# Weight load and fp16 high/low split in smaller pieces during the recurrence: high halves on the scalar engine, own buffer for the modulation weights, and retimed gate and row work on the vector engine

A Trainium2 kernel in raw Bass, reviewed for correctness before it was run.

## The reference

~~~python
import numpy as np
import jax
import jax.numpy as jnp
def _softmax(x, axis=-1):
    return jax.nn.softmax(x, axis=axis)
def _gelu(x):
    return jax.nn.gelu(x, approximate=True)
def _silu(x):
    return jax.nn.silu(x)
def _sigmoid(x):
    return jax.nn.sigmoid(x)
def _layernorm(x, axis=-1, eps=1e-05):
    m = jnp.mean(x, axis=axis, keepdims=True)
    v = jnp.var(x, axis=axis, keepdims=True)
    return (x - m) / jnp.sqrt(v + eps)
def _scatter_add(tgt, idx, src, axis=0):
    return tgt.at[idx].add(src)
def _segment_sum(src, seg, n):
    return jax.ops.segment_sum(src, seg, n)
kernel_name = 'mk_cond_resid_d2_seqx_r8_5a005d'
def setup_inputs(seed: int=0):
    np.random.seed(seed)
    _w = jnp.asarray
    def _rec_inputs():
        import jax
        import jax.numpy as jnp
        _rk = jax.random.key(seed)
        x = -1.394e-06 + 0.9999 * jax.random.normal(jax.random.fold_in(_rk, 1), (16, 128, 256), jnp.float32)
        _lenS = 128 - jax.random.randint(jax.random.fold_in(_rk, 7), (16,), 0, max(1, 128 // 4) + 1, jnp.int32)
        _lenS2 = 128 - jax.random.randint(jax.random.fold_in(_rk, 8), (16,), 0, max(1, 128 // 4) + 1, jnp.int32)
        cond_2048 = -0.00499425 + 1.0058 * jax.random.normal(jax.random.fold_in(_rk, 11), (16, 256), jnp.float32)
        return (x, cond_2048)
    x, cond_2048 = _rec_inputs()
    def _L0_cond_setup():
        import jax, jax.numpy as jnp
        import numpy as np
        B, T, D = (16, 128, 256)
        key = jax.random.key(seed)
        k0, k1, k2, k3 = jax.random.split(key, 4)
        scale = 1.0 / np.sqrt(D)
        return {'initial_state': jax.random.normal(k0, (B, D), jnp.float32), 'inputs': jax.random.normal(k1, (B, T, D), jnp.float32), 'W_ih': jax.random.normal(k2, (D, 3 * D), jnp.float32) * scale, 'W_hh': jax.random.normal(k3, (D, 3 * D), jnp.float32) * scale, 'b_ih': jnp.zeros((3 * D,), jnp.float32), 'b_hh': jnp.zeros((3 * D,), jnp.float32)}
    _L0_cond_all = _L0_cond_setup()
    _L0_cond_in = {k: v for k, v in _L0_cond_all.items() if k in ('W_ih', 'W_hh', 'b_ih', 'b_hh')}
    del _L0_cond_all
    def _L1_cond_setup():
        import jax, jax.numpy as jnp
        import numpy as np
        DIM = 256
        H = 16
        DH = 128
        INNER = H * DH
        MLP = 4 * DIM
        B, T = (2, 256)
        EPS = 1e-06
        def _ln(x):
            mu = jnp.mean(x, axis=-1, keepdims=True)
            var = jnp.var(x, axis=-1, keepdims=True)
            return (x - mu) * jax.lax.rsqrt(var + EPS)
        key = jax.random.key(seed)
        ks = jax.random.split(key, 12)
        s = 0.02
        return {'x': jax.random.normal(ks[0], (B, T, DIM), jnp.float32), 'timestep_embed': jax.random.normal(ks[1], (B, DIM), jnp.float32), 'ada_w': jax.random.normal(ks[2], (DIM, 6 * DIM), jnp.float32) * s, 'ada_b': jnp.zeros((6 * DIM,), jnp.float32), 'qkv_w': jax.random.normal(ks[3], (DIM, 3 * INNER), jnp.float32) * s, 'qkv_b': jnp.zeros((3 * INNER,), jnp.float32), 'out_w': jax.random.normal(ks[4], (INNER, DIM), jnp.float32) * s, 'out_b': jnp.zeros((DIM,), jnp.float32), 'ffn_w1': jax.random.normal(ks[5], (DIM, MLP), jnp.float32) * s, 'ffn_b1': jnp.zeros((MLP,), jnp.float32), 'ffn_w2': jax.random.normal(ks[6], (MLP, DIM), jnp.float32) * s, 'ffn_b2': jnp.zeros((DIM,), jnp.float32)}
    _L1_cond_all = _L1_cond_setup()
    _L1_cond_in = {k: v for k, v in _L1_cond_all.items() if k in ('ada_w', 'ada_b', 'qkv_w', 'qkv_b', 'out_w', 'out_b', 'ffn_w1', 'ffn_b1', 'ffn_w2', 'ffn_b2')}
    del _L1_cond_all
    return {'x': x, 'cond_2048': cond_2048, 'L0_cond_W_ih': _L0_cond_in['W_ih'], 'L0_cond_W_hh': _L0_cond_in['W_hh'], 'L0_cond_b_ih': _L0_cond_in['b_ih'], 'L0_cond_b_hh': _L0_cond_in['b_hh'], 'L1_cond_ada_w': _L1_cond_in['ada_w'], 'L1_cond_ada_b': _L1_cond_in['ada_b'], 'L1_cond_qkv_w': _L1_cond_in['qkv_w'], 'L1_cond_qkv_b': _L1_cond_in['qkv_b'], 'L1_cond_out_w': _L1_cond_in['out_w'], 'L1_cond_out_b': _L1_cond_in['out_b'], 'L1_cond_ffn_w1': _L1_cond_in['ffn_w1'], 'L1_cond_ffn_b1': _L1_cond_in['ffn_b1'], 'L1_cond_ffn_w2': _L1_cond_in['ffn_w2'], 'L1_cond_ffn_b2': _L1_cond_in['ffn_b2']}
def reference(x, cond_2048, L0_cond_W_ih, L0_cond_W_hh, L0_cond_b_ih, L0_cond_b_hh, L1_cond_ada_w, L1_cond_ada_b, L1_cond_qkv_w, L1_cond_qkv_b, L1_cond_out_w, L1_cond_out_b, L1_cond_ffn_w1, L1_cond_ffn_b1, L1_cond_ffn_w2, L1_cond_ffn_b2):
    import jax
    import jax.numpy as jnp
    def _L0_cond_ref(initial_state, inputs, W_ih, W_hh, b_ih, b_hh):
        import jax, jax.numpy as jnp
        import numpy as np
        B, T, D = (16, 128, 256)
        def cell(h, x):
            gi = x @ W_ih + b_ih
            gh = h @ W_hh + b_hh
            i_r, i_z, i_n = jnp.split(gi, 3, axis=-1)
            h_r, h_z, h_n = jnp.split(gh, 3, axis=-1)
            r = jax.nn.sigmoid(i_r + h_r)
            z = jax.nn.sigmoid(i_z + h_z)
            n = jnp.tanh(i_n + r * h_n)
            h_new = (1.0 - z) * n + z * h
            return (h_new, h_new)
        xs = jnp.swapaxes(inputs, 0, 1)
        _, hs = jax.lax.scan(cell, initial_state, xs)
        return jnp.swapaxes(hs, 0, 1)
    def _L1_cond_ref(x, timestep_embed, ada_w, ada_b, qkv_w, qkv_b, out_w, out_b, ffn_w1, ffn_b1, ffn_w2, ffn_b2):
        import jax, jax.numpy as jnp
        import numpy as np
        DIM = 256
        H = 16
        DH = 128
        INNER = H * DH
        MLP = 4 * DIM
        B, T = (2, 256)
        EPS = 1e-06
        def _ln(x):
            mu = jnp.mean(x, axis=-1, keepdims=True)
            var = jnp.var(x, axis=-1, keepdims=True)
            return (x - mu) * jax.lax.rsqrt(var + EPS)
        Bc, Tc, D = x.shape
        ada = (timestep_embed @ ada_w + ada_b)[:, None, :]
        shift1, scale1, gate1, shift2, scale2, gate2 = jnp.split(ada, 6, axis=-1)
        x1 = _ln(x) * (1.0 + scale1) + shift1
        qkv = (x1 @ qkv_w + qkv_b).reshape(Bc, Tc, 3, H, DH)
        q, k, v = (qkv[:, :, 0], qkv[:, :, 1], qkv[:, :, 2])
        scale = DH ** (-0.5)
        attn = jnp.einsum('bthd,bshd->bhts', q, k) * scale
        attn = jax.nn.softmax(attn, axis=-1)
        attn_out = jnp.einsum('bhts,bshd->bthd', attn, v).reshape(Bc, Tc, INNER)
        attn_out = attn_out @ out_w + out_b
        x = x + gate1 * attn_out
        x2 = _ln(x) * (1.0 + scale2) + shift2
        h = jax.nn.gelu(x2 @ ffn_w1 + ffn_b1, approximate=False)
        x = x + gate2 * (h @ ffn_w2 + ffn_b2)
        return x
    x = x + _L0_cond_ref(cond_2048, x, L0_cond_W_ih, L0_cond_W_hh, L0_cond_b_ih, L0_cond_b_hh)
    x = x + _L1_cond_ref(x, cond_2048, L1_cond_ada_w, L1_cond_ada_b, L1_cond_qkv_w, L1_cond_qkv_b, L1_cond_out_w, L1_cond_out_b, L1_cond_ffn_w1, L1_cond_ffn_b1, L1_cond_ffn_w2, L1_cond_ffn_b2)
    return x
_drawn_inputs = setup_inputs
def setup_inputs(seed=0):
    import zlib
    import numpy as np
    out = dict(_drawn_inputs(seed))
    spreads = {'L0_cond_b_ih': (0.0, 0.1),
     'L0_cond_b_hh': (0.0, 0.1),
     'L1_cond_ada_b': (0.0, 0.684),
     'L1_cond_qkv_b': (0.0, 0.519),
     'L1_cond_out_b': (0.0, 0.538),
     'L1_cond_ffn_b1': (0.0, 0.8),
     'L1_cond_ffn_b2': (0.0, 0.493)}
    factors = {'L1_cond_qkv_w': 3.415, 'L1_cond_ffn_w1': 3.03, 'L1_cond_ffn_w2': 2.818}
    for name, (base, spread) in spreads.items():
        noise = np.random.default_rng([zlib.crc32(name.encode()), seed]).standard_normal(out[name].shape)
        drawn = base * np.exp(spread * noise) if base else spread * noise
        out[name] = jnp.asarray(drawn.astype(out[name].dtype))
    for name, factor in factors.items():
        out[name] = (out[name] * factor).astype(out[name].dtype)
    return out
~~~

## The kernel before

This version passed the check below.

Parts that the change does not touch are left out, as marked.

~~~python
import concourse.bass as bass
from concourse import mybir
from contextlib import ExitStack
P = 128
B, T, D = 16, 128, 256
KD = D // P
GATES = 3 * D
GM = GATES // P
H, DH = 16, 128
INNER = H * DH
MLP = 4 * D
FM = MLP // P
ADA = 6 * D // P
QUAD = 4
NG = B // QUAD
N = QUAD * T
BS = 8
NBL = T // BS
GB = KD * B
assert BS * B == P
EPS = 1e-6
SCALE = DH ** -0.5
CH = 2048
EARLY = 4
BI, BH, BA, BQ = 0, GM, 2 * GM, 2 * GM + ADA
BO = BQ + 3 * H
B1 = BO + KD
B2 = B1 + FM
NB = B2 + KD
SH1, SC1, G1, SH2, SC2, G2 = (i * KD for i in range(6))
def build(nc, x, cond, W_ih, W_hh, b_ih, b_hh, ada_w, ada_b, qkv_w, qkv_b, out_w, out_b,
          f1_w, f1_b, f2_w, f2_b, out):
    f32, f16 = mybir.dt.float32, mybir.dt.float16
    ALU, ACT, AX = mybir.AluOpType, mybir.ActivationFunctionType, mybir.AxisListType
    ctx = ExitStack()
    with ctx:
        def sb(name, shape, dt=f32, scope=ctx):
            return scope.enter_context(nc.sbuf_tensor(name, shape, dt))
        def sem(name):
            return ctx.enter_context(nc.semaphore(name))
        ident = sb("ident", [P, P])
        ident16 = sb("ident16", [P, P], f16)
        w_hi = sb("w_hi", [P, 10 * CH], f16)
        w_lo = sb("w_lo", [P, 10 * CH], f16)
        bT = sb("bT", [P, NB])
        ada = sb("ada", [P, ADA, B])
        gbo = sb("gbo", [P, KD, B])
        gb2 = sb("gb2", [P, KD, B])
        xr = sb("xr", [P, KD, B, T])
        y_hi = sb("y_hi", [P, KD, B, T], f16)
        y_lo = sb("y_lo", [P, KD, B, T], f16)
        nhalf = sb("nhalf", [P, 8])
        gru = ExitStack()
        stage = sb("stage", [P, 2, CH], f32, gru)
        wg32 = sb("wg32", [P, 2, KD, GATES], f32, gru)
        adaw = stage[:, :, :].rearrange("p s c -> p (s c)")[:, 0:KD * 6 * D].rearrange("p (k c) -> p k c", k=KD)
        brow = sb("brow", [NB, P], f32, gru)
        crow = sb("crow", [B, D], f32, gru)
        whh_hi = sb("whh_hi", [P, KD, GATES], f16, gru)
        whh_lo = sb("whh_lo", [P, KD, GATES], f16, gru)
        wih_hi = sb("wih_hi", [P, KD, GATES], f16, gru)
        wih_lo = sb("wih_lo", [P, KD, GATES], f16, gru)
        bx32 = sb("bx32", [P, BS * GM * B], f32, gru)
        bx_hi = sb("bx_hi", [P, BS * GM * B], f16, gru)
        bx_lo = sb("bx_lo", [P, BS * GM * B], f16, gru)
        bx = sb("bx", [P, GM], f32, gru)
        bn32 = sb("bn32", [P, 2, BS, KD, B], f32, gru)
        condT = sb("condT", [P, KD, B], f32, gru)
        xin = sb("xin", [P, D], f32, gru)
        x32 = sb("x32", [P, 2, KD, P], f32, gru)
        xb_hi = sb("xb_hi", [P, KD, P], f16, gru)
        xb_lo = sb("xb_lo", [P, KD, P], f16, gru)
        grz = [sb(f"grz{i}", [P, 2, BS, 2 * GB], f16, gru) for i in (0, 1)]
        gnb = [sb(f"gnb{i}", [P, 2, BS, GB, 2], f16, gru) for i in (0, 1)]
        hs = sb("hs", [P, 2, BS, GB, 2], f32, gru)
        h_hi = sb("h_hi", [P, GB, 2], f16, gru)
        h_lo = sb("h_lo", [P, GB], f16, gru)
        zr = sb("zr", [P, GB, 2], f32, gru)
        zz = sb("zz", [P, GB, 2], f32, gru)
# ... lines 80 to 104 left out
        qT_lo = sb("qT_lo", [P, N], f16)
        kT_hi = sb("kT_hi", [P, N], f16)
        kT_lo = sb("kT_lo", [P, N], f16)
        v_hi = sb("v_hi", [P, 2, N], f16)
        v_lo = sb("v_lo", [P, 2, N], f16)
        pT_hi = sb("pT_hi", [P, N], f16)
        pT_lo = sb("pT_lo", [P, N], f16)
        aT_hi = sb("aT_hi", [P, N], f16)
        aT_lo = sb("aT_lo", [P, N], f16)
        prob = sb("prob", [P, QUAD, T])
        pn = sb("pn", [P, 2, QUAD, T])
        mx = sb("mx", [P, QUAD])
        nmx = sb("nmx", [P, QUAD])
        den = sb("den", [P, QUAD])
        rden = sb("rden", [P, QUAD])
        gated = sb("gated", [P, KD, QUAD, T])
        hf = sb("hf", [P, 2, N])
        hid_hi = sb("hid_hi", [P, 2, N], f16)
        hid_lo = sb("hid_lo", [P, 2, N], f16)
        yT = sb("yT", [P, KD, QUAD, T])
        ynat = sb("ynat", [P, 2, D])
        bank = [ctx.enter_context(nc.psum_tensor(f"bank{i}", [P, 512], f32)) for i in range(8)]
        wq_hi = w_hi[:, 0:6 * CH].rearrange("p (k c) -> p k c", k=KD)
        wq_lo = w_lo[:, 0:6 * CH].rearrange("p (k c) -> p k c", k=KD)
        wo_hi = w_hi[:, 6 * CH:8 * CH]
        wo_lo = w_lo[:, 6 * CH:8 * CH]
        w1_hi = w_hi[:, 8 * CH:9 * CH].rearrange("p (k c) -> p k c", k=KD)
        w1_lo = w_lo[:, 8 * CH:9 * CH].rearrange("p (k c) -> p k c", k=KD)
        w2_hi = w_hi[:, 9 * CH:10 * CH].rearrange("p (m c) -> p m c", m=FM)
        w2_lo = w_lo[:, 9 * CH:10 * CH].rearrange("p (m c) -> p m c", m=FM)
        def sems(names):
            return [sem(n) for n in names.split()]
        stage_in = sems("stage_in0 stage_in1")
        (rows_in, gatew_in, x_in, adaw_in, ident0, ident_ok, const_ok, small_T, small_sb, cond_ok, zeros_ok,
         wg_hi, wg_lo, ada_mm, ada_add, ada_ok, bx_a, bx_b, bx_c, bx_ok, bn_a, bn_ok, chunk_hi, chunk_lo) = sems(
             "rows_in gatew_in x_in adaw_in ident0 ident_ok const_ok small_T small_sb cond_ok zeros_ok "
             "wg_hi wg_lo ada_mm ada_add ada_ok bx_a bx_b bx_c bx_ok bn_a bn_ok chunk_hi chunk_lo")
        (r_mm, hn_mm, z_mm, r_ok, z_ok, oz_ok, n_ok, npre_ok, u_ok, hhi_ok, h32_ok, hlo_ok) = sems(
            "r_mm hn_mm z_mm r_ok z_ok oz_ok n_ok npre_ok u_ok hhi_ok h32_ok hlo_ok")
        xt_T, xt_32, xt_hi, xt_lo, rz_mm, nb_mm, rz_hi, nb_hi, rz_lo, nb_lo = sems(
            "xt_T xt_32 xt_hi xt_lo rz_mm nb_mm rz_hi nb_hi rz_lo nb_lo")
        xrb_ok, xr_ok, lb_T, lb_nat, lb_st, lb_a, lb_b, lb_c, lb_r, lb_xn, lb_B, lb_m, lb_y, lb_hi, lb_lo = sems(
            "xrb_ok xr_ok lb_T lb_nat lb_st lb_a lb_b lb_c lb_r lb_xn lb_B lb_m lb_y lb_hi lb_lo")
        (ln_in, ln_ag, ln_T, ln_nat, ln_st, ln_ve, ln_rstd, ln_xn, ln_B, ln_y, ln_hi, ln_lo) = sems(
            "ln_in ln_ag ln_T ln_nat ln_st ln_ve ln_rstd ln_xn ln_B ln_y ln_hi ln_lo")
        (q_mm, k_mm, v_mm, s_mm, p_T, a_mm, o_mm, q_h, k_h, v_h, q_l, k_l, v_l, s_mx, s_nm, s_exp, s_rd, s_pn,
         p_h, p_l, a_h, a_l, o_gated, o_res) = sems(
             "q_mm k_mm v_mm s_mm p_T a_mm o_mm q_h k_h v_h q_l k_l v_l s_mx s_nm s_exp s_rd s_pn "
             "p_h p_l a_h a_l o_gated o_res")
        (f_up, f_gelu, f_hi, f_lo, f_down, f_gated, f_sum, f_out, y_T, y_nat) = sems(
            "f_up f_gelu f_hi f_lo f_down f_gated f_sum f_out y_T y_nat")
        y_out = sems("y_out0 y_out1")
        block = ctx.enter_context(nc.Block())
        qkv_v = qkv_w.rearrange("(k p) c -> p k c", p=P)
        wo_v = out_w.rearrange("(h p) d -> p h d", p=P)
        chunks = [qkv_v[:, c // 3, (c % 3) * CH:(c % 3 + 1) * CH] for c in range(6)]
        chunks += [wo_v[:, 0:8, :], wo_v[:, 8:16, :], f1_w.rearrange("(k p) c -> p k c", p=P),
                   f2_w.rearrange("(m p) d -> p m d", p=P)]
        NC = len(chunks)
        def cols(at, n):
            return slice(at, at + n) if isinstance(at, int) else bass.ds(at, n)
        @block.sync
        def _(sp):
            for at, src, n in ((BI, b_ih, GM), (BH, b_hh, GM), (BA, ada_b, ADA), (BQ, qkv_b, 3 * H), (BO, out_b, KD),
                               (B1, f1_b, FM), (B2, f2_b, KD)):
                sp.dma_start(brow[at:at + n, :], src.rearrange("(n p) -> n p", p=P)).then_inc(rows_in, 16)
            sp.dma_start(crow[:, :], cond).then_inc(rows_in, 16)
            for n, w in enumerate((W_ih, W_hh)):
                sp.dma_start(wg32[:, n, :, :], w.rearrange("(k p) c -> p k c", p=P)).then_inc(gatew_in, 16)
            def load_x(n):
                for t in range(BS):
                    sp.dma_start(xin[t * B:(t + 1) * B, :], x[:, n * BS + t, :]).then_inc(x_in, 16)
            def load_chunk(c):
                dst, src = stage[:, c % 2, :], chunks[c]
                sp.dma_start(dst if c < 6 else dst.rearrange("p (a b) -> p a b", a=src.shape[1]),
                             src).then_inc(stage_in[c % 2], 16)
            load_x(0)
            sp.dma_start(adaw, ada_w.rearrange("(k p) c -> p k c", p=P)).then_inc(adaw_in, 16)
            for n in range(1, NBL):
                sp.wait_ge(xt_T, n)
                load_x(n)
                if n == 1:
                    sp.wait_ge(ada_mm, 1)
                    load_chunk(0)
                if n <= NC - 1:
                    if n >= 2:
                        sp.wait_ge(chunk_lo, n - 1)
                    load_chunk(n)
            with sp.Fori(0, B - 1, 2) as b:
                for u in (0, 1):
                    sp.wait_ge(y_nat, b + u + 1)
                    sp.dma_start(out[b + u], ynat[:, u, :]).then_inc(y_out[u], 16)
            for u in (0, 1):
                sp.wait_ge(y_out[u], 16 * B // 2)
        @block.gpsimd
        def _(pool):
            nc.gpsimd.memset(ident[:, :], 0.0).then_inc(ident0, 1)
            pool.wait_ge(ident0, 1)
            nc.gpsimd.affine_select(out=ident[:, :], in_=ident[:, :], compare_op=ALU.not_equal, fill=1.0, base=0,
                                    pattern=[[-1, P]], channel_multiplier=1).then_inc(ident_ok, 1)
            pool.wait_ge(ident_ok, 1)
            nc.gpsimd.tensor_copy(ident16[:, :], ident[:, :]).then_inc(const_ok, 1)
            nc.gpsimd.memset(nhalf[:, :], -0.5).then_inc(const_ok, 1)
            mul, add, sub = ALU.mult, ALU.add, ALU.subtract
            gtt, gts = nc.gpsimd.tensor_tensor, nc.gpsimd.tensor_scalar
            def x_low(n):
                pool.wait_ge(xt_hi, n + 1)
                pool.wait_ge(xt_32, n + 1)
                gtt(xb_lo[:, :, :], x32[:, n % 2, :, :], xb_hi[:, :, :], sub).then_inc(xt_lo, 1)
            def keep_rows(n):
                pool.wait_ge(xrb_ok, KD * (n + 1))
                nc.gpsimd.tensor_copy(xr[:, :, :, cols(n * BS, BS)].rearrange("p k b t -> p k t b"),
                                      xrb[:, :, :].rearrange("p k (t b) -> p k t b", b=B)).then_inc(xr_ok, 1)
            def row_stats(n):
                even_mean, even_m2, odd_mean, odd_m2 = (stb[:, i:i + 1] for i in (1, 2, 4, 5))
                pool.wait_ge(lb_st, n + 1)
                gtt(lb[:, 0:1], even_mean, odd_mean, add)
                gtt(lb[:, 1:2], even_mean, odd_mean, sub)
                gtt(lb[:, 2:3], even_m2, odd_m2, add).then_inc(lb_a, 1)
                pool.wait_ge(lb_a, n + 1)
                gts(lb[:, 3:4], lb[:, 0:1], 0.5, None, mul)
                gtt(lb[:, 4:5], lb[:, 1:2], lb[:, 1:2], mul)
                gts(lb[:, 5:6], lb[:, 2:3], 1.0 / D, EPS, mul, add).then_inc(lb_b, 1)
                pool.wait_ge(lb_b, n + 1)
                gts(lb[:, 4:5], lb[:, 4:5], 0.25, None, mul).then_inc(lb_c, 1)
                pool.wait_ge(lb_c, 2 * n + 1)
                gtt(lb[:, 6:7], lb[:, 4:5], lb[:, 5:6], add).then_inc(lb_c, 1)
                pool.wait_ge(lb_c, 2 * n + 2)
                gtt(lb[:, 7:8], lb[:, 6:7], nhalf[:, 0:1], ALU.pow).then_inc(lb_r, 1)
            def y_low(n):
                pool.wait_ge(lb_hi, n + 1)
                at = cols(n * BS, BS)
                gtt(y_lo[:, :, :, at].rearrange("p k b t -> p k t b"),
                    yb[:, :, :].rearrange("p k (t b) -> p k t b", b=B),
                    y_hi[:, :, :, at].rearrange("p k b t -> p k t b"), sub).then_inc(lb_lo, 1)
            def split_chunk(c):
                at = slice(c * CH, (c + 1) * CH)
                pool.wait_ge(stage_in[c % 2], 16 * (c // 2 + 1))
                nc.gpsimd.tensor_copy(w_hi[:, at], stage[:, c % 2, :]).then_inc(chunk_hi, 1)
                pool.wait_ge(chunk_hi, c + 1)
                gtt(w_lo[:, at], stage[:, c % 2, :], w_hi[:, at], sub).then_inc(chunk_lo, 1)
            pool.wait_ge(const_ok, 2)
            x_low(0)
            for n in range(NBL + 1):
                if n < NBL - 1:
                    x_low(n + 1)
                if n > 0:
                    keep_rows(n - 1)
                if n > 0:
                    row_stats(n - 1)
                if n < NC:
                    split_chunk(n)
                if n > 0:
                    y_low(n - 1)
            nc.gpsimd.memset(nhalf2[:, :], -0.5).then_inc(const_ok, 1)
            pool.wait_ge(o_res, NG)
            with pool.Fori(0, NG) as q:
                for u in (0, 1):
                    pool.wait_ge(ln_T, q * 2)
                    nc.gpsimd.tensor_copy(tin[:, u, :, :, :].rearrange("p j k t -> p k j t"),
                                          xr2[:, :, cols(q * QUAD + 2 * u, 2), :]).then_inc(ln_in, 1)
            pool.wait_ge(ln_ve, 1)
            pool.wait_ge(const_ok, 3)
            gtt(rstd[:, :], veps[:, :], nhalf2[:, :], ALU.pow).then_inc(ln_rstd, 1)
            with pool.Fori(0, NG) as q:
                for u in (0, 1):
                    pair = cols(q * QUAD + 2 * u, 2)
                    pool.wait_ge(ln_hi, q * 2 + (u + 1))
                    gtt(y_lo[:, :, pair, :].rearrange("p k j t -> p j k t"), yf[:, u, :, :, :],
                        y_hi[:, :, pair, :].rearrange("p k j t -> p j k t"), sub).then_inc(ln_lo, 1)
        @block.tensor
        def _(pe):
# ... lines 277 to 289 left out
            def x_bias(n, rz):
                cut = BS * 2 * GB
                ps, at, last_read = (bank[2], slice(0, cut), rz_lo) if rz else (bank[3], slice(cut, None), nb_lo)
                if not (isinstance(n, int) and n == 0):
                    pe.wait_ge(last_read, 2 * n if rz else n)
                for half, first in ((bx_hi, True), (bx_lo, False)):
                    nc.tensor.matmul(ps[:, 0:cut if rz else cut // 2], ident16[:, :], half[:, at], start=first,
                                     stop=False, skip_group_check=True)
            def x_tile(n, m):
# ... lines 299 to 306 left out
                if m in (3, 5):
                    mm.then_inc(nb_mm if m == 5 else rz_mm, 1)
            def rows_T(n):
                pe.wait_ge(xrb_ok, (n + 1) * KD)
# ... lines 311 to 336 left out
            def modulation(tiles):
                for m in tiles:
                    for k in range(KD):
                        mm = nc.tensor.matmul(bank[5][:, m * B:(m + 1) * B], adaw[:, k, m * P:(m + 1) * P],
                                              condT[:, k, :], start=(k == 0), stop=(k == KD - 1))
                if tiles[-1] == ADA - 1:
                    mm.then_inc(ada_mm, 1)
            pe.wait_ge(bn_ok, 2)
            rb, hb, zb = bank[0], bank[6], bank[7]
            hb2 = hb[:, 0:2 * GB].rearrange("p (j s) -> p j s", s=2)
            def gru_step(r, par, s):
                t1 = r * BS + (s + 1)
                if s == 0:
                    pe.wait_ge(rz_lo, r * 2 + 2)
                    pe.wait_ge(nb_lo, r + 1)
                pe.wait_ge(oz_ok, t1)
                for ps, c in ((rb, 0), (zb, GB)):
                    for i in (0, 1):
                        nc.tensor.matmul(ps[:, 0:GB], ident16[:, :], grz[i][:, par, s, c:c + GB], start=(i == 0),
                                         stop=False, skip_group_check=True)
                pe.wait_ge(npre_ok, t1)
                for i in (0, 1):
                    nc.tensor.matmul(hb[:, 0:2 * GB], ident16[:, :], gnb[i][:, par, s, :, :], start=(i == 0),
                                     stop=False, skip_group_check=True)
                pe.wait_ge(hhi_ok, t1)
                for m0, out, done in ((0, lambda m: rb[:, m * B:(m + 1) * B], r_mm),
                                      (4, lambda m: hb2[:, m * B:(m + 1) * B, 0], hn_mm),
                                      (2, lambda m: zb[:, m * B:(m + 1) * B], z_mm)):
                    for m in range(2):
                        for k in range(KD):
                            w = slice((m0 + m) * P, (m0 + m + 1) * P)
                            for half in (whh_hi, whh_lo):
                                nc.tensor.matmul(out(m), half[:, k, w], h_hi[:, k * B:(k + 1) * B, 1], start=False,
                                                 stop=False, skip_group_check=True)
                    if m0 == 0:
# ... lines 372 to 377 left out
                    mm.then_inc(done, 1)
            def gru_block(r, par, rows, ahead):
                for s in range(BS):
                    gru_step(r, par, s)
                    if ahead:
# ... lines 383 to 395 left out
                        elif s == 6:
                            x_tile(r + 1, 3)
                    if rows and s == 2:
                        rows_T(r - 1)
                    if rows and s == 5:
                        rows_back(r - 1)
                    if not rows and s in (1, 4, 5, 7):
                        pe.wait_ge(adaw_in, 16)
                        modulation({1: (0, 1, 2), 4: (3, 4), 5: (5, 6, 7), 7: (8, 9, 10, 11)}[s])
            gru_block(0, 0, False, True)
            with pe.Fori(1, NBL - 2, 2) as r:
                gru_block(r, 1, True, True)
                gru_block(r + 1, 0, True, True)
            gru_block(NBL - 1, 1, True, False)
            rows_T(NBL - 1)
            rows_back(NBL - 1)
            pe.wait_ge(lb_lo, NBL)
            pe.wait_ge(chunk_lo, NC)
            def layer_norm():
                with pe.Fori(0, NG) as q:
                    for u in (0, 1):
                        pe.wait_ge(ln_nat, q * 2)
                        pe.wait_ge(ln_in, q * 2 + (u + 1))
                        for i in range(2 * KD):
                            mm = nc.tensor.transpose(bank[u][:, i * P:(i + 1) * P], tin[:, u, i // KD, i % KD, :],
                                                     ident[:, :])
                        mm.then_inc(ln_T, 1)
                with pe.Fori(0, NG) as q:
                    for u in (0, 1):
                        pe.wait_ge(ln_xn, q * 2 + (u + 1))
# ... lines 426 to 431 left out
            def project_out(g, i, static):
                pe.wait_ge(a_l, g * H + (i - 2))
                if static and i == 3:
                    pe.wait_ge(o_gated, g)
                for k in range(KD):
# ... lines 437 to 500 left out
            def feed_forward(g, m):
                quad = cols(g * QUAD, QUAD)
                if m < FM:
                    pe.wait_ge(f_gelu, g * FM + max(m - 1, 0))
                    w = slice(m * P, (m + 1) * P)
                    for k in range(KD):
# ... lines 507 to 509 left out
                if m > 0:
                    pe.wait_ge(f_lo, g * FM + m)
                    if m == 1:
                        pe.wait_ge(f_gated, g)
# ... lines 514 to 537 left out
        def _(act):
            copy, ident_f = ACT.Copy, ACT.Identity
            def x_full(n, par):
# ... lines 541 to 543 left out
                nc.scalar.activation(x32[:, par, :, :], bank[1][:, 0:D].rearrange("p (k c) -> p k c", k=KD),
                                     copy).then_inc(xt_32, 1)
            def x_high(n):
                act.wait_ge(xt_T, n + 1)
                nc.scalar.activation(xb_hi[:, :, :], bank[1][:, 0:D].rearrange("p (k c) -> p k c", k=KD),
                                     copy).then_inc(xt_hi, 1)
            def rz_high(n, par):
                act.wait_ge(rz_mm, n + 1)
                nc.scalar.activation(grz[0][:, par, :, :], bank[2][:, :].rearrange("p (t c) -> p t c", t=BS), copy
                                     ).then_inc(rz_hi, 1)
            def nb_high(n, par):
                act.wait_ge(nb_mm, n + 1)
                nc.scalar.activation(gnb[0][:, par, :, :, 1], bank[3][:, 0:BS * GB].rearrange("p (t c) -> p t c", t=BS),
                                     copy).then_inc(nb_hi, 1)
            def rows_full(n):
                act.wait_ge(lb_T, n + 1)
                nc.scalar.activation(natb[:, :], bank[4][:, 0:D], copy).then_inc(lb_nat, 1)
            def y_high(n):
                act.wait_ge(lb_y, n + 1)
                for k in range(KD):
                    op = nc.scalar.activation(y_hi[:, k, :, cols(n * BS, BS)].rearrange("p b t -> p t b"),
                                              yb[:, k, :].rearrange("p (t b) -> p t b", b=B), copy)
                op.then_inc(lb_hi, 1)
            act.wait_ge(gatew_in, 32)
            nc.scalar.activation(wih_hi[:, :, :], wg32[:, 0, :, :], copy).then_inc(wg_hi, 1)
            nc.scalar.activation(whh_hi[:, :, :], wg32[:, 1, :, :], copy).then_inc(wg_hi, 1)
            x_full(0, 0)
            x_high(0)
            act.wait_ge(bn_ok, 1)
            nb_high(0, 0)
            rz_high(0, 0)
            act.wait_ge(zeros_ok, 1)
            nc.scalar.activation(zg[:, 0:GM], bx[:, :], ACT.Sigmoid).then_inc(oz_ok, 1)
            def gru_block(r, par, rows, ahead):
                for s in range(BS):
                    t1 = r * BS + (s + 1)
# ... lines 580 to 585 left out
                    nc.scalar.activation(nu[:, :, 0], npre[:, :, 1], ACT.Tanh).then_inc(n_ok, 1)
                    if ahead:
                        if s == 1:
                            x_high(r + 1)
                        elif s == 2:
                            x_full(r + 1, 1 - par)
                        elif s == 4:
                            nb_high(r + 1, 1 - par)
                        elif s == 6:
                            rz_high(r + 1, 1 - par)
                    if rows and s == 2:
                        rows_full(r - 1)
                    if rows and s == 7:
                        y_high(r - 1)
            gru_block(0, 0, False, True)
            with act.Fori(1, NBL - 2, 2) as r:
                gru_block(r, 1, True, True)
                gru_block(r + 1, 0, True, True)
            gru_block(NBL - 1, 1, True, False)
            rows_full(NBL - 1)
            y_high(NBL - 1)
            def layer_norm():
                with act.Fori(0, NG) as q:
                    for u in (0, 1):
                        act.wait_ge(ln_T, q * 2 + (u + 1))
                        nc.scalar.activation(nat[:, cols(q * QUAD + 2 * u, 2), :],
                                             bank[u][:, :].rearrange("p (j d) -> p j d", j=2), copy
                                             ).then_inc(ln_nat, 1)
                with act.Fori(0, NG) as q:
                    for u in (0, 1):
                        act.wait_ge(ln_y, q * 2 + (u + 1))
                        nc.scalar.activation(y_hi[:, :, cols(q * QUAD + 2 * u, 2), :].rearrange("p k j t -> p j k t"),
                                             yf[:, u, :, :, :], copy).then_inc(ln_hi, 1)
            def step(g, i, u, static):
                new, soft = (not static or i < H), (not static or 1 <= i <= H)
# ... lines 621 to 629 left out
                if new:
                    act.wait_ge(q_mm, done + 1)
                    act.wait_ge(s_mm, done)
                    nc.scalar.activation(qT_hi[:, :], bank[0][:, :], ident_f,
                                         bias=bT[:, cols(i + BQ, 1)]).then_inc(q_h, 1)
                if old:
                    act.wait_ge(p_T, done - 1)
                    nc.scalar.activation(pT_hi[:, :], bank[4][:, :], copy).then_inc(p_h, 1)
                if new:
                    act.wait_ge(k_mm, done + 1)
                    nc.scalar.activation(kT_hi[:, :], bank[1][:, :], ident_f,
                                         bias=bT[:, cols(i + BQ + H, 1)]).then_inc(k_h, 1)
                if old:
                    act.wait_ge(a_mm, done - 1)
                    nc.scalar.activation(aT_hi[:, :], bank[5][:, :], ident_f,
                                         bias=bT[:, cols(i + BQ + 2 * H - 2, 1)]).then_inc(a_h, 1)
                if new:
                    act.wait_ge(v_mm, done + 1)
                    nc.scalar.activation(v_hi[:, u, :], bank[2][:, :], copy).then_inc(v_h, 1)
            def gate(g, base, bias, gate_tile):
                for k in range(KD):
# ... lines 651 to 667 left out
            def feed_forward(g, m):
                last = g * FM + max(m - 1, 0)
                act.wait_ge(f_up, g * FM + (m + 1))
                act.wait_ge(f_lo, last)
                nc.scalar.activation(hf[:, m % 2, :], bank[m % 2][:, :], ACT.Gelu,
                                     bias=bT[:, B1 + m:B1 + m + 1]).then_inc(f_gelu, 1)
                act.wait_ge(f_gelu, g * FM + (m + 1))
                act.wait_ge(f_down, last)
                nc.scalar.activation(hid_hi[:, m % 2, :], hf[:, m % 2, :], copy).then_inc(f_hi, 1)
            def gate_group(g):
                act.wait_ge(f_down, g * FM + FM)
                act.wait_ge(f_sum, g)
                gate(g, 4, gb2, G2).then_inc(f_gated, 1)
            def rows_out(g):
                for j in range(QUAD):
                    act.wait_ge(y_T, g * QUAD + (j + 1))
                    act.wait_ge(y_out[j % 2], g * 32 + 16 * (j // 2))
                    nc.scalar.activation(ynat[:, j % 2, :], bank[2 + j % 2][:, 0:D], copy).then_inc(y_nat, 1)
            for m in range(EARLY):
                feed_forward(0, m)
# ... lines 688 to 700 left out
        def _(dve):
# ... lines 702 to 707 left out
            dve.wait_ge(small_T, 1)
            copy(bT[:, :], bank[0][:, 0:NB]).then_inc(small_sb, 1)
            copy(condT[:, :, :], bank[0][:, P:P + GB].rearrange("p (k b) -> p k b", k=KD)).then_inc(cond_ok, 1)
            dve.wait_ge(small_sb, 1)
            tt(bx[:, 0:4], bT[:, BI:BI + 4], bT[:, BH:BH + 4], ALU.add).then_inc(bx_a, 1)
            copy(bx[:, 4:6], bT[:, BI + 4:BI + 6]).then_inc(bx_a, 1)
            copy(bn32[:, :, :, :, :].rearrange("p r t k b -> p (r t) k b"),
                 bT[:, BH + 4:BH + 6].unsqueeze(1).unsqueeze(3).broadcast_to([P, 2 * BS, KD, B])).then_inc(bn_a, 1)
# ... lines 716 to 723 left out
            nb = [g[:, :, :, :, 0].rearrange("p r t j -> p (r t j)") for g in gnb]
            copy(nb[0], bn).then_inc(bn_ok, 1)
            dve.wait_ge(bx_b, 2)
            copy(bx_hi[:, :], bx32[:, :]).then_inc(bx_c, 1)
            dve.wait_ge(bn_ok, 1)
            tt(nb[1], bn, nb[0], ALU.subtract).then_inc(bn_ok, 1)
# ... lines 730 to 732 left out
            cond_row = condT[:, :, :].rearrange("p k b -> p (k b)")
            copy(hs[:, 1, BS - 1, :, 1], cond_row).then_inc(zeros_ok, 1)
            copy(h_hi[:, :, 1], cond_row).then_inc(hhi_ok, 1)
            dve.wait_ge(hhi_ok, 1)
            tt(h_lo[:, :], cond_row, h_hi[:, :, 1], ALU.subtract).then_inc(hlo_ok, 1)
# ... lines 738 to 740 left out
            def modulation():
                dve.wait_ge(ada_mm, 1)
                tt(ada[:, :, :], bank[5][:, 0:ADA * B].rearrange("p (m b) -> p m b", b=B),
                   bT[:, BA:BA + ADA].unsqueeze(2).broadcast_to([P, ADA, B]), ALU.add).then_inc(ada_add, 1)
# ... lines 745 to 747 left out
                for dst, gate_tile, bias in ((gbo, G1, BO), (gb2, G2, B2)):
                    tt(dst[:, :, :], ada[:, gate_tile:gate_tile + KD, :],
                       bT[:, bias:bias + KD].unsqueeze(2).broadcast_to([P, KD, B]), ALU.mult).then_inc(ada_ok, 1)
            def rz_low(n, par, half):
                t, c = slice(half * BS // 2, (half + 1) * BS // 2), BS * GB
                if half == 0:
                    dve.wait_ge(rz_hi, n + 1)
                tt(grz[1][:, par, t, :], bank[2][:, half * c:(half + 1) * c].rearrange("p (t c) -> p t c", t=BS // 2),
                   grz[0][:, par, t, :], ALU.subtract).then_inc(rz_lo, 1)
            def nb_low(n, par):
                dve.wait_ge(nb_hi, n + 1)
                tt(gnb[1][:, par, :, :, 1], bank[3][:, 0:BS * GB].rearrange("p (t c) -> p t c", t=BS),
                   gnb[0][:, par, :, :, 1], ALU.subtract).then_inc(nb_lo, 1)
            def rows_sum(n, par, k):
                if k == 0:
                    dve.wait_ge(h32_ok, (n + 1) * BS)
# ... lines 764 to 771 left out
            def rows_norm(n):
                dve.wait_ge(lb_r, n + 1)
                ts(xnb[:, :], natb[:, :], lb[:, 3:4], lb[:, 7:8], ALU.subtract, ALU.mult).then_inc(lb_xn, 1)
            def modulate(dst, src, tile, op, done, n):
                tt(dst[:, :, :].rearrange("p k (t b) -> p k t b", b=B), src.rearrange("p (k t b) -> p k t b", k=KD, b=B),
                   ada[:, tile:tile + KD, :].unsqueeze(2).broadcast_to([P, KD, BS, B]), op).then_inc(done, 1)
# ... lines 778 to 789 left out
            def gru_block(r, par, rows, ahead):
                for s in range(BS):
# ... lines 792 to 797 left out
                    dve.wait_ge(z_ok, t1)
                    before = hs[:, 1 - par, BS - 1, :, 1] if s == 0 else hs[:, par, s - 1, :, 1]
                    tt(nu[:, :, 1], zg[:, :], before, ALU.mult).then_inc(u_ok, 1)
                    dve.wait_ge(u_ok, t1)
                    dve.wait_ge(n_ok, t1)
                    gates = (zz[:, :, :].rearrange("p j s -> p (j s)"), nu[:, :, :].rearrange("p j s -> p (j s)"),
                             0.0, ALU.mult, ALU.add)
                    nc.vector.tensor_tensor_scan(h_hi[:, :, :].rearrange("p j s -> p (j s)"), *gates
                                                 ).then_inc(hhi_ok, 1)
                    nc.vector.tensor_tensor_scan(hs[:, par, s, :, :].rearrange("p j s -> p (j s)"), *gates
                                                 ).then_inc(h32_ok, 1)
                    dve.wait_ge(h32_ok, t1)
                    tt(h_lo[:, :], hs[:, par, s, :, 1], h_hi[:, :, 1], ALU.subtract).then_inc(hlo_ok, 1)
                    if rows:
                        if s < KD:
                            rows_sum(r - 1, 1 - par, s)
                        elif s in rows_stage:
                            rows_stage[s](r - 1)
                    elif s == BS - 1:
                        modulation()
                    if ahead and s == 4:
                        nb_low(r + 1, 1 - par)
                    if ahead and s in (6, 7):
                        rz_low(r + 1, 1 - par, s - 6)
            rows_stage = {2: rows_stats, 4: rows_norm, 5: rows_scale, 6: rows_shift}
            gru_block(0, 0, False, True)
            with dve.Fori(1, NBL - 2, 2) as r:
                gru_block(r, 1, True, True)
                gru_block(r + 1, 0, True, True)
            gru_block(NBL - 1, 1, True, False)
            for k in range(KD):
                rows_sum(NBL - 1, 1, k)
            for s in rows_stage:
                rows_stage[s](NBL - 1)
            def layer_norm():
                with dve.Fori(0, NG) as q:
# ... lines 834 to 915 left out
            def feed_forward(g, m):
                dve.wait_ge(f_hi, g * FM + (m + 1))
                tt(hid_lo[:, m % 2, :], hf[:, m % 2, :], hid_hi[:, m % 2, :], ALU.subtract).then_inc(f_lo, 1)
            def sum_group(g):
# ... lines 920 to 942 left out
_INS = ["x", "cond_2048", "L0_cond_W_ih", "L0_cond_W_hh", "L0_cond_b_ih", "L0_cond_b_hh", "L1_cond_ada_w",
        "L1_cond_ada_b", "L1_cond_qkv_w", "L1_cond_qkv_b", "L1_cond_out_w", "L1_cond_out_b", "L1_cond_ffn_w1",
        "L1_cond_ffn_b1", "L1_cond_ffn_w2", "L1_cond_ffn_b2"]
def kernel(**inputs):
# ... lines 947 to 951 left out
    for name in _INS:
        a = _np.ascontiguousarray(inputs[name])
        arrays[f"in_{name}"] = a
        args.append(nc.dram_tensor(f"in_{name}", a.shape, mybir.dt.from_np(a.dtype), kind="ExternalInput").ap())
    args.append(nc.dram_tensor("out", (B, T, D), mybir.dt.float32, kind="ExternalOutput").ap())
# ... lines 957 to 960 left out
~~~

## The change

The change spreads the fp16 high/low split of the attention and feed-forward weights evenly over the recurrent blocks. Weights arrive in fourteen chunks of 1536 columns, double-buffered in `stage`. The scalar engine rounds each 512-column piece into `w_hi` at steps 0, 3 and 5 of a block, and GpSimd subtracts to fill `w_lo`. The modulation weights get their own buffer so that chunk loads can start at once. On the vector engine the second half of `rz_low` moves into the block that uses it, and both `rows_sum` tiles run at step 0.

~~~diff
--- before.py
+++ after.py
@@ -1,7 +1,8 @@
 import concourse.bass as bass
 from concourse import mybir
 from contextlib import ExitStack
+import math
 P = 128
 B, T, D = 16, 128, 256
 KD = D // P
 GATES = 3 * D
@@ -19,9 +20,13 @@
 GB = KD * B
 assert BS * B == P
 EPS = 1e-6
 SCALE = DH ** -0.5
-CH = 2048
+CH = 1536
+PIECE = CH // 3
+WCOLS = (3 * INNER * KD + H * D + KD * MLP + FM * D)
+NC = -(-WCOLS // CH)
+assert NC == NBL - 2
 EARLY = 4
 BI, BH, BA, BQ = 0, GM, 2 * GM, 2 * GM + ADA
 BO = BQ + 3 * H
 B1 = BO + KD
@@ -39,10 +44,10 @@
         def sem(name):
             return ctx.enter_context(nc.semaphore(name))
         ident = sb("ident", [P, P])
         ident16 = sb("ident16", [P, P], f16)
-        w_hi = sb("w_hi", [P, 10 * CH], f16)
-        w_lo = sb("w_lo", [P, 10 * CH], f16)
+        w_hi = sb("w_hi", [P, NC * CH], f16)
+        w_lo = sb("w_lo", [P, WCOLS], f16)
         bT = sb("bT", [P, NB])
         ada = sb("ada", [P, ADA, B])
         gbo = sb("gbo", [P, KD, B])
         gb2 = sb("gb2", [P, KD, B])
@@ -52,9 +57,9 @@
         nhalf = sb("nhalf", [P, 8])
         gru = ExitStack()
         stage = sb("stage", [P, 2, CH], f32, gru)
         wg32 = sb("wg32", [P, 2, KD, GATES], f32, gru)
-        adaw = stage[:, :, :].rearrange("p s c -> p (s c)")[:, 0:KD * 6 * D].rearrange("p (k c) -> p k c", k=KD)
+        adaw = sb("adaw", [P, KD, 6 * D], f32, gru)
         brow = sb("brow", [NB, P], f32, gru)
         crow = sb("crow", [B, D], f32, gru)
         whh_hi = sb("whh_hi", [P, KD, GATES], f16, gru)
         whh_lo = sb("whh_lo", [P, KD, GATES], f16, gru)
@@ -123,16 +128,15 @@
         hid_lo = sb("hid_lo", [P, 2, N], f16)
         yT = sb("yT", [P, KD, QUAD, T])
         ynat = sb("ynat", [P, 2, D])
         bank = [ctx.enter_context(nc.psum_tensor(f"bank{i}", [P, 512], f32)) for i in range(8)]
-        wq_hi = w_hi[:, 0:6 * CH].rearrange("p (k c) -> p k c", k=KD)
-        wq_lo = w_lo[:, 0:6 * CH].rearrange("p (k c) -> p k c", k=KD)
-        wo_hi = w_hi[:, 6 * CH:8 * CH]
-        wo_lo = w_lo[:, 6 * CH:8 * CH]
-        w1_hi = w_hi[:, 8 * CH:9 * CH].rearrange("p (k c) -> p k c", k=KD)
-        w1_lo = w_lo[:, 8 * CH:9 * CH].rearrange("p (k c) -> p k c", k=KD)
-        w2_hi = w_hi[:, 9 * CH:10 * CH].rearrange("p (m c) -> p m c", m=FM)
-        w2_lo = w_lo[:, 9 * CH:10 * CH].rearrange("p (m c) -> p m c", m=FM)
+        AT_O = KD * 3 * INNER
+        AT_1 = AT_O + H * D
+        AT_2 = AT_1 + KD * MLP
+        wq_hi, wq_lo = (w[:, 0:AT_O].rearrange("p (k c) -> p k c", k=KD) for w in (w_hi, w_lo))
+        wo_hi, wo_lo = (w[:, AT_O:AT_1] for w in (w_hi, w_lo))
+        w1_hi, w1_lo = (w[:, AT_1:AT_2].rearrange("p (k c) -> p k c", k=KD) for w in (w_hi, w_lo))
+        w2_hi, w2_lo = (w[:, AT_2:WCOLS].rearrange("p (m c) -> p m c", m=FM) for w in (w_hi, w_lo))
         def sems(names):
             return [sem(n) for n in names.split()]
         stage_in = sems("stage_in0 stage_in1")
         (rows_in, gatew_in, x_in, adaw_in, ident0, ident_ok, const_ok, small_T, small_sb, cond_ok, zeros_ok,
@@ -156,12 +160,20 @@
         y_out = sems("y_out0 y_out1")
         block = ctx.enter_context(nc.Block())
         qkv_v = qkv_w.rearrange("(k p) c -> p k c", p=P)
         wo_v = out_w.rearrange("(h p) d -> p h d", p=P)
-        chunks = [qkv_v[:, c // 3, (c % 3) * CH:(c % 3 + 1) * CH] for c in range(6)]
-        chunks += [wo_v[:, 0:8, :], wo_v[:, 8:16, :], f1_w.rearrange("(k p) c -> p k c", p=P),
-                   f2_w.rearrange("(m p) d -> p m d", p=P)]
-        NC = len(chunks)
+        w1_v = f1_w.rearrange("(k p) c -> p k c", p=P)
+        w2_v = f2_w.rearrange("(m p) d -> p m d", p=P)
+        per_k, half, heads = 3 * INNER // CH, CH // 2, CH // D
+        chunks = [[(half * i, qkv_v[:, c // per_k, (c % per_k) * CH + half * i:(c % per_k) * CH + half * (i + 1)])
+                   for i in (0, 1)] for c in range(KD * per_k)]
+        chunks += [[(half * i, wo_v[:, heads * c + heads // 2 * i:heads * c + heads // 2 * (i + 1), :]) for i in (0, 1)]
+                   for c in (0, 1)]
+        chunks += [[(0, wo_v[:, 2 * heads:H, :]), (2 * PIECE, w1_v[:, 0, 0:PIECE])],
+                   [(0, w1_v[:, 0, PIECE:MLP]), (PIECE, w1_v[:, 1, :])],
+                   [(0, w2_v[:, 0:3, :]), (half, w2_v[:, 3:6, :])],
+                   [(0, w2_v[:, 6, :]), (D, w2_v[:, 7, :])]]
+        assert len(chunks) == NC
         def cols(at, n):
             return slice(at, at + n) if isinstance(at, int) else bass.ds(at, n)
         @block.sync
         def _(sp):
@@ -174,23 +186,24 @@
             def load_x(n):
                 for t in range(BS):
                     sp.dma_start(xin[t * B:(t + 1) * B, :], x[:, n * BS + t, :]).then_inc(x_in, 16)
             def load_chunk(c):
-                dst, src = stage[:, c % 2, :], chunks[c]
-                sp.dma_start(dst if c < 6 else dst.rearrange("p (a b) -> p a b", a=src.shape[1]),
-                             src).then_inc(stage_in[c % 2], 16)
+                if c >= 2:
+                    sp.wait_ge(chunk_lo, 3 * (c - 1))
+                for at, src in chunks[c]:
+                    n = math.prod(src.shape[1:])
+                    dst = stage[:, c % 2, at:at + n]
+                    sp.dma_start(dst if len(src.shape) == 2 else dst.rearrange("p (a b) -> p a b", a=src.shape[1]),
+                                 src).then_inc(stage_in[c % 2], 16)
             load_x(0)
-            sp.dma_start(adaw, ada_w.rearrange("(k p) c -> p k c", p=P)).then_inc(adaw_in, 16)
+            sp.dma_start(adaw[:, :, :], ada_w.rearrange("(k p) c -> p k c", p=P)).then_inc(adaw_in, 16)
+            for c in (0, 1):
+                load_chunk(c)
             for n in range(1, NBL):
                 sp.wait_ge(xt_T, n)
                 load_x(n)
-                if n == 1:
-                    sp.wait_ge(ada_mm, 1)
-                    load_chunk(0)
-                if n <= NC - 1:
-                    if n >= 2:
-                        sp.wait_ge(chunk_lo, n - 1)
-                    load_chunk(n)
+                if 3 <= n <= NC:
+                    load_chunk(n - 1)
             with sp.Fori(0, B - 1, 2) as b:
                 for u in (0, 1):
                     sp.wait_ge(y_nat, b + u + 1)
                     sp.dma_start(out[b + u], ynat[:, u, :]).then_inc(y_out[u], 16)
@@ -237,24 +250,23 @@
                 gtt(y_lo[:, :, :, at].rearrange("p k b t -> p k t b"),
                     yb[:, :, :].rearrange("p k (t b) -> p k t b", b=B),
                     y_hi[:, :, :, at].rearrange("p k b t -> p k t b"), sub).then_inc(lb_lo, 1)
             def split_chunk(c):
-                at = slice(c * CH, (c + 1) * CH)
-                pool.wait_ge(stage_in[c % 2], 16 * (c // 2 + 1))
-                nc.gpsimd.tensor_copy(w_hi[:, at], stage[:, c % 2, :]).then_inc(chunk_hi, 1)
-                pool.wait_ge(chunk_hi, c + 1)
-                gtt(w_lo[:, at], stage[:, c % 2, :], w_hi[:, at], sub).then_inc(chunk_lo, 1)
+                for i in range(min(3, (WCOLS - c * CH) // PIECE)):
+                    at = slice(c * CH + i * PIECE, c * CH + (i + 1) * PIECE)
+                    pool.wait_ge(chunk_hi, 3 * c + i + 1)
+                    gtt(w_lo[:, at], stage[:, c % 2, i * PIECE:(i + 1) * PIECE], w_hi[:, at], sub
+                        ).then_inc(chunk_lo, 1)
             pool.wait_ge(const_ok, 2)
             x_low(0)
             for n in range(NBL + 1):
                 if n < NBL - 1:
                     x_low(n + 1)
                 if n > 0:
                     keep_rows(n - 1)
-                if n > 0:
                     row_stats(n - 1)
-                if n < NC:
-                    split_chunk(n)
+                if 1 <= n <= NC:
+                    split_chunk(n - 1)
                 if n > 0:
                     y_low(n - 1)
             nc.gpsimd.memset(nhalf2[:, :], -0.5).then_inc(const_ok, 1)
             pool.wait_ge(o_res, NG)
@@ -346,10 +358,12 @@
             hb2 = hb[:, 0:2 * GB].rearrange("p (j s) -> p j s", s=2)
             def gru_step(r, par, s):
                 t1 = r * BS + (s + 1)
                 if s == 0:
+                    pe.wait_ge(rz_lo, r * 2 + 1)
+                    pe.wait_ge(nb_lo, r + 1)
+                if s == BS // 2:
                     pe.wait_ge(rz_lo, r * 2 + 2)
-                    pe.wait_ge(nb_lo, r + 1)
                 pe.wait_ge(oz_ok, t1)
                 for ps, c in ((rb, 0), (zb, GB)):
                     for i in (0, 1):
                         nc.tensor.matmul(ps[:, 0:GB], ident16[:, :], grz[i][:, par, s, c:c + GB], start=(i == 0),
@@ -409,9 +423,9 @@
             gru_block(NBL - 1, 1, True, False)
             rows_T(NBL - 1)
             rows_back(NBL - 1)
             pe.wait_ge(lb_lo, NBL)
-            pe.wait_ge(chunk_lo, NC)
+            pe.wait_ge(chunk_lo, WCOLS // PIECE)
             def layer_norm():
                 with pe.Fori(0, NG) as q:
                     for u in (0, 1):
                         pe.wait_ge(ln_nat, q * 2)
@@ -563,8 +577,13 @@
                 for k in range(KD):
                     op = nc.scalar.activation(y_hi[:, k, :, cols(n * BS, BS)].rearrange("p b t -> p t b"),
                                               yb[:, k, :].rearrange("p (t b) -> p t b", b=B), copy)
                 op.then_inc(lb_hi, 1)
+            def piece_high(r, par, i):
+                if i == 0:
+                    act.wait_ge(stage_in[1 - par], r * 16 + (32 - 16 * par if par == 0 else 16))
+                nc.scalar.activation(w_hi[:, cols((r - 1) * CH + i * PIECE, PIECE)],
+                                     stage[:, 1 - par, i * PIECE:(i + 1) * PIECE], copy).then_inc(chunk_hi, 1)
             act.wait_ge(gatew_in, 32)
             nc.scalar.activation(wih_hi[:, :, :], wg32[:, 0, :, :], copy).then_inc(wg_hi, 1)
             nc.scalar.activation(whh_hi[:, :, :], wg32[:, 1, :, :], copy).then_inc(wg_hi, 1)
             x_full(0, 0)
@@ -594,8 +613,10 @@
                         elif s == 6:
                             rz_high(r + 1, 1 - par)
                     if rows and s == 2:
                         rows_full(r - 1)
+                    if rows and ahead and s in (0, 3, 5):
+                        piece_high(r, par, {0: 0, 3: 1, 5: 2}[s])
                     if rows and s == 7:
                         y_high(r - 1)
             gru_block(0, 0, False, True)
             with act.Fori(1, NBL - 2, 2) as r:
@@ -807,19 +828,22 @@
                     nc.vector.tensor_tensor_scan(hs[:, par, s, :, :].rearrange("p j s -> p (j s)"), *gates
                                                  ).then_inc(h32_ok, 1)
                     dve.wait_ge(h32_ok, t1)
                     tt(h_lo[:, :], hs[:, par, s, :, 1], h_hi[:, :, 1], ALU.subtract).then_inc(hlo_ok, 1)
+                    if s == 1 and not (isinstance(r, int) and r == 0):
+                        rz_low(r, par, 1)
                     if rows:
-                        if s < KD:
-                            rows_sum(r - 1, 1 - par, s)
+                        if s == 0:
+                            for k in range(KD):
+                                rows_sum(r - 1, 1 - par, k)
                         elif s in rows_stage:
                             rows_stage[s](r - 1)
                     elif s == BS - 1:
                         modulation()
                     if ahead and s == 4:
                         nb_low(r + 1, 1 - par)
-                    if ahead and s in (6, 7):
-                        rz_low(r + 1, 1 - par, s - 6)
+                    if ahead and s == 7:
+                        rz_low(r + 1, 1 - par, 0)
             rows_stage = {2: rows_stats, 4: rows_norm, 5: rows_scale, 6: rows_shift}
             gru_block(0, 0, False, True)
             with dve.Fori(1, NBL - 2, 2) as r:
                 gru_block(r, 1, True, True)
~~~

## The check

The check is the build for the chip, then a run in the instruction-level simulator with its race detector on. The run must end, and the outputs must be finite and agree with the reference within bounds. The ways it can end:

A. it passes
B. a data race: two accesses to the same memory (SBUF, PSUM or DRAM) that nothing orders, a PSUM bank conflict among them
C. a semaphore race: a wait that different increments can meet, or an increment or clear that is not ordered with a wait and can change what the wait sees
D. deadlock or hang: instructions wait on each other for ever, whether the build finds the cycle, the simulator stops, or the run times out
E. NaN or inf turns up in an output or on the way
F. wrong values: finite, but they differ from the reference by more than the check allows
G. a read of memory that was never written or still holds another tile's data, or an access out of bounds
H. the build refuses the kernel: no space, an operand or instruction that the hardware rules do not allow, or a check of the builder such as low-precision accumulation
I. the chip stops the program with an error

## The review, before the run

**Sizes and layout.** `WCOLS` is 12288 + 4096 + 2048 + 2048 = 20480, so `NC` is 14 and `assert NC == NBL - 2` holds. The chunks are eight for qkv, two for the output projection and four for the rest, of which only chunk 10 mixes two matrices.
- Chunk 10 starts at 15360. Its four remaining heads end at 16384, which is `AT_1`.
- Chunk 11 covers 16896 to 18432, which is `AT_2`.
- Chunk 13 holds 512 columns and ends at 20480.

Every destination agrees with the `wq`, `wo`, `w1` and `w2` views.

**Short last chunk.** `piece_high` still copies three pieces at r = 14. The last two come from old chunk 11 data in `stage`, so they are written memory. They land at 20480 to 21504, inside `w_hi` with its `NC * CH` columns, and nothing reads them. GpSimd does one piece there, so `chunk_lo` ends at 39 + 1 = 40 = `WCOLS // PIECE`, which is the TensorE wait.

**Space.** `adaw` adds 12288 bytes per partition, `stage` gives back 4096 and `w_hi` grows by 2048. The visible recurrent-phase tensors plus an allowance for the hidden ones come to about 200 KB, against roughly 208 KiB usable.

**Reuse of `stage`.** `load_chunk(c)` waits for `chunk_lo` at `3 * (c - 1)`, meaning chunks 0 to c-2 are split. Each `chunk_lo` increment follows its `chunk_hi`, so ScalarE's read is finished too. There is no overwrite in flight.

**`w_hi` to `w_lo`.** `pool.wait_ge(chunk_hi, 3 * c + i + 1)` matches three ScalarE increments per chunk, in order.

**`rz_low` retiming.** Half 0 of block r is done before r starts, and half 1 at step 1 of r. TensorE waits for `2r + 1` at step 0 and `2r + 2` at step 4. `x_bias` waits for `2 * n`, so `bank[2]` is not overwritten before half 1 is read. The hidden TensorE step for `x_bias` must come after step 1. The visible ScalarE schedule suggests it does.

**`rows_sum`.** Both tiles now run at step 0, earlier than before and ahead of `x_full(r + 1, 1 - par)` at step 2.

**`stage_in` counts: the doubtful place.** Each chunk is now two DMAs, each with `.then_inc(stage_in[c % 2], 16)`, so a chunk adds 32 to its slot's semaphore. `piece_high` handles c = r - 1 and waits for `r * 16 + (32 - 16 * par if par == 0 else 16)`.

- Odd r has par = 1 and uses `stage_in[0]`, with c even. The semaphore holds 32(c/2 + 1) = 16r + 16 once chunk c has landed. The wait asks for 16r + 16, so at r = 1 it is 32 against 32. This is correct.
- Even r has par = 0 and uses `stage_in[1]`, with c odd. The semaphore holds 32(c + 1)/2 = 16r once chunk c has landed. The conditional yields 32, so the wait asks for 16r + 32. At r = 2 it is 64, while chunk 1 has brought only 32.

The missing 32 can come only from chunk 3, the next one in slot 1. SP issues `load_chunk(3)` only after `sp.wait_ge(chunk_lo, 3 * (c - 1))`, which is 6. `chunk_lo` stands at 3 after chunk 0. The next three need `chunk_hi` 4 to 6, which come from `piece_high(2, 0, i)`, the very code that is waiting.

ScalarE therefore waits for SP, SP for GpSimd and GpSimd for ScalarE. No other code increments `stage_in[1]`. ScalarE stops at step 0 of block 2, so the gates stop and TensorE and VectorE soon stall too.

**What could come first.** Blocks 0 and 1 use only the correct odd-r wait. The handoffs traced there are ordered, and no builder rule appears broken. Numerics are not reached. The even-r threshold in `piece_high` deserves the least trust.

Chances: A 2%, B 2%, C 1%, D 92%, E 0.5%, F 0.5%, G 0.5%, H 1%, I 0.5%.

Forecast: D

## The result

The version deadlocked.

~~~text
DeadlockException: Deadlock detected!
simulate(): machine quiescent with 40 timeline(s) still parked — deadlock:
  core 0 I-115: parked on SemWait { wait: SyncWait { sync_type: semaphore, id: 125, ant_name: Some("chunk_lo"), wait_mode: sem_ge_imm, wait_value: Some(6), wait_reg: None }, receive_overhead_ns: 0 }
  core 0 I-1848: parked on DeviceAcquire { device: Engine { engine: PE, component: WAIT_STAGE }, role: OTHER, parts: DeviceParts { mask: 65535, mode: 0 } }
  core 0 I-1848: parked on SemWait { wait: SyncWait { sync_type: semaphore, id: 131, ant_name: Some("oz_ok"), wait_mode: sem_ge_reg, wait_value: None, wait_reg: Some("PE_tmp_1845") }, receive_overhead_ns: 29 }
  core 0 I-1849: parked on DeviceAcquire { device: Engine { engine: PE, component: WAIT_STAGE }, role: OTHER, parts: DeviceParts { mask: 65535, mode: 0 } }
  core 0 I-1850: parked on DeviceAcquire { device: Engine { engine: PE, component: WAIT_STAGE }, role: OTHER, parts: DeviceParts { mask: 65535, mode: 0 } }
  core 0 I-1851: parked on DeviceAcquire { device: Engine { engine: PE, component: WAIT_STAGE }, role: OTHER, parts: DeviceParts { mask: 65535, mode: 0 } }
  core 0 I-1853: parked on DeviceAcquire { device: Engine { engine: PE, component: WAIT_STAGE }, role: OTHER, parts: DeviceParts { mask: 65535, mode: 0 } }
  core 0 I-1854: parked on DeviceAcquire { device: Engine { engine: PE, component: WAIT_STAGE }, role: OTHER, parts: DeviceParts { mask: 65535, mode: 0 } }
  core 0 I-1856: parked on DeviceAcquire { device: Engine { engine: PE, component: WAIT_STAGE }, role: OTHER, parts: DeviceParts { mask: 65535, mode: 0 } }
  core 0 I-1857: parked on DeviceAcquire { device: Engine { engine: PE, component: WAIT_STAGE }, role: OTHER, parts: DeviceParts { mask: 65535, mode: 0 } }
  core 0 I-1866: parked on DeviceAcquire { device: Engine { engine: PE, component: WAIT_STAGE }, role: OTHER, parts: DeviceParts { mask: 6
~~~

## The repair

A later version passed the same check. Against the failing version:

~~~diff
--- before.py
+++ after.py
@@ -574,19 +574,19 @@
                 nc.scalar.activation(natb[:, :], bank[4][:, 0:D], copy).then_inc(lb_nat, 1)
             def y_high(n):
                 act.wait_ge(lb_y, n + 1)
                 for k in range(KD):
                     op = nc.scalar.activation(y_hi[:, k, :, cols(n * BS, BS)].rearrange("p b t -> p t b"),
                                               yb[:, k, :].rearrange("p (t b) -> p t b", b=B), copy)
                 op.then_inc(lb_hi, 1)
             def piece_high(r, par, i):
                 if i == 0:
-                    act.wait_ge(stage_in[1 - par], r * 16 + (32 - 16 * par if par == 0 else 16))
+                    act.wait_ge(stage_in[1 - par], (r + par) * 16)
                 nc.scalar.activation(w_hi[:, cols((r - 1) * CH + i * PIECE, PIECE)],
                                      stage[:, 1 - par, i * PIECE:(i + 1) * PIECE], copy).then_inc(chunk_hi, 1)
             act.wait_ge(gatew_in, 32)
             nc.scalar.activation(wih_hi[:, :, :], wg32[:, 0, :, :], copy).then_inc(wg_hi, 1)
             nc.scalar.activation(whh_hi[:, :, :], wg32[:, 1, :, :], copy).then_inc(wg_hi, 1)
             x_full(0, 0)
             x_high(0)
             act.wait_ge(bn_ok, 1)
             nb_high(0, 0)
~~~

## Why

**The fault.** The cause is the threshold in `piece_high`: `act.wait_ge(stage_in[1 - par], r * 16 + (32 - 16 * par if par == 0 else 16))`. In block r, ScalarE handles chunk c = r - 1 in slot 1 - par. A chunk is now two DMAs, and `load_chunk` puts 16 on `stage_in[c % 2]` for each, so each chunk adds 32 to its slot.

- Odd r, par = 1, slot 0: after chunk c the semaphore holds 16r + 16. The expression gives 16r + 16.
- Even r, par = 0, slot 1: after chunk c the semaphore holds 16r. The conditional takes its first branch, 32, so the wait asks for 16r + 32. That is one whole chunk too many.

**Order of events.** ScalarE passes block 1: it asks for 32 and chunk 0 brought 32. Chunk 0 is split, so `chunk_lo` reaches 3. In block 2, ScalarE issues the `Tanh` of step 0 and then meets `piece_high(2, 0, 0)`, which asks for `stage_in[1]` at 64. Chunk 1 brought 32.

The other 32 can only come from chunk 3. SP reaches `load_chunk(3)` in its trip n = 4, and there it first runs `sp.wait_ge(chunk_lo, 3 * (c - 1))`, that is 6. The first printed line is this wait: `chunk_lo` with `wait_value: Some(6)`, a value that no other wait on `chunk_lo` in the shown code asks for.

`chunk_lo` 4 to 6 come from `split_chunk(1)`, in GpSimd's trip n = 2. In that trip `x_low(3)` stands earlier and waits for `xt_hi` at 4. ScalarE gives that in `x_high(3)`, at step 1 of block 2, behind the wait it is parked on. Past that, `split_chunk(1)` would still need `chunk_hi` 4 to 6, which come from `piece_high(2, 0, i)` itself. So ScalarE waits for SP, SP for GpSimd, and GpSimd for ScalarE.

TensorE then starves. The printed line has it on `oz_ok` with a register value, and the entries on its wait stage are instructions queued there.

Even without the cycle the last wait could not be met. At r = 14 it asks for 256, while slot 1 receives seven chunks, 224 in all.

**The repair.** It changes one line: the threshold becomes `(r + par) * 16`. That is 16r + 16 for odd r, as before, and 16r for even r, exactly the total after chunk r - 1. At r = 2 it is 32, and at r = 14 it is 224.

This cures the fault and does not weaken the guard. The wait still needs both DMAs of the chunk in full. The next chunk of that slot cannot supply part of the count early, because its load waits until this chunk has been split. The reload guard, the piece counts, the short last chunk, the `rz_low` and `rows_sum` retiming and the separate `adaw` are untouched, and the repaired version passed with them as they are.

**Not settled.** The tool's list is cut off, so ScalarE's wait on `stage_in[1]` and GpSimd's wait are not printed. Their places follow from code order. The step at which TensorE parked is not shown, because its wait value is in a register and part of its code is left out.

## On a chip

The program would hang on a chip too, because the missing increments sit behind a cycle of waits that no timing can break. This rests on the semaphore arithmetic of the code and on the Trainium skill's page "Debugging Trainium Hangs", which lists an unsatisfiable set of semaphore waits as a usual cause of a hang; no chip run is shown.

## The review in hindsight

The forecast and the named line were both right. The deciding step was to work out the threshold separately for odd and even r and put it beside what the slot receives: "At r = 2 it is 64, while chunk 1 has brought only 32." It then asked who could supply the missing 32 and found SP behind `chunk_lo` at 6, the value the tool printed.

One link is placed loosely. The review writes "The next three need `chunk_hi` 4 to 6, which come from `piece_high(2, 0, i)`, the very code that is waiting." The dependency is true, but in trip n = 2 GpSimd meets `x_low(3)` before `split_chunk(1)`. Its wait for `xt_hi` at 4 already depends on ScalarE's step 1 of block 2. The cycle still runs through ScalarE, SP and GpSimd, but GpSimd stops at an earlier wait.

A shorter proof was also available: at r = 14 the wait asks for 256, more than the 224 that slot 1 ever receives.

## What to carry to other kernels

When a transfer is cut into more DMAs, recompute every threshold on its semaphore, for each slot and each loop parity, with the first and the last trip in numbers. Compare the last threshold with the total the semaphore ever receives; a larger threshold can never be met. In a double buffer with one semaphore per slot and a reload that waits for the release, a threshold one chunk too high also asks for a load that itself waits until the current chunk is released, so the program stops at the first such trip.
